# A change to a kernel

A Trainium2 kernel in raw Bass. Each change is traced through the code before it is run; then its result is given, and at the end why.

## The inputs

From the reference program:

~~~python
kernel_name = 'mk_flamingo_gated_d1_seqx_r8_3669c9'
~~~

The reference program's inputs, by name, type and shape:

~~~text
x: float32 [32, 128, 128]
ctx_1024: float32 [32, 120, 128]
mask_SxS2_ik0: int32 [128, 120]
g_xattn: float32 [1]
g_ffn: float32 [1]
L0_xattn_Wq: float32 [128, 128]
L0_xattn_bq: float32 [128]
L0_xattn_Wk: float32 [128, 128]
L0_xattn_bk: float32 [128]
L0_xattn_Wv: float32 [128, 128]
L0_xattn_bv: float32 [128]
L0_xattn_Wo: float32 [128, 128]
L0_xattn_bo: float32 [128]
L0_ffn_gate_w: float32 [128, 8]
L0_ffn_gate_b: float32 [8]
L0_ffn_w1: float32 [8, 128, 512]
L0_ffn_b1: float32 [8, 512]
L0_ffn_w2: float32 [8, 512, 128]
L0_ffn_b2: float32 [8, 128]
~~~

## The kernel

This version passes the check below. Parts that the changes do not touch are left out, as marked.

~~~python
from contextlib import ExitStack
import concourse.bass as bass
from concourse import mybir
F32 = mybir.dt.float32
F32R = mybir.dt.float32r
I32 = mybir.dt.int32
U32 = mybir.dt.uint32
ALU = mybir.AluOpType
ACT = mybir.ActivationFunctionType
AX_X = mybir.AxisListType.X
B, LQ, D = 32, 128, 128
LK = 120
# ... lines 13 to 15 left out
GB = 4
NG = B // GB
HG = 4
NHG = NH // HG
NP = GB * NHG
TOK = GB * LQ
KEYS = GB * LK
EPS = 1e-5
MASKED = -1e30
NR = GB * NG + 6
EXTRAS = {0: (("V", 0), ("C", 1)), 1: (("K", 1), ("PROJ", -1)),
          2: (("Z", 1), ("Q", 1)), 3: (("Z2", -1), ("GATE", -1))}
FIRST = ("C", "Z", "K", "Q", "V")
SB = (5, 1, 2)
NB = len(SB)
SB0 = [sum(SB[:b]) for b in range(NB)]
LAST = [SB0[b] + SB[b] for b in range(NB)]
TS = 256
TH = TS // 128
FULL = [(2 * n * TOK - NE * (TS - 1)) // TS for n in LAST[:-1]]
HS = 128
SINGLES = NE + 1
PAIRED = ((2 * NG * TOK + NE * (HS - 1)) // HS - SINGLES + 1) // 2
NTB = [n - b for n, b in zip(FULL + [PAIRED], [0] + FULL)] + [SINGLES]
UNIT = [TS] * NB + [HS]
NPH = len(NTB)
NTM = max(NTB)
CAP = NG * TOK
NJ = CAP // TS
ROWS = NE * CAP + NE * TS
W_B1 = FF + NC * D
W_B2 = W_B1 + NC
WROW = W_B2 + D
NW = 6
NZ = 6
ROUTE_1, ROUTE = 4, 17
R_COUNT = 10
R_POS = 13
NTAB = 12
ZW, Z_TOK, Z_EXP = D + 4, D, D + 1
NYO = 10
NDP = NYO + 6
TRASH = 2 + NDP * TS
UB = GB
NU = B // UB
SU = 2
LOADS = [(0, SU), (SU, UB)] + [(UB * u, UB * u + UB) for u in range(1, NU)]
STORES = [(UB * u, UB * u + UB) for u in range(NU - 1)] + [(B - UB, B - SU), (B - SU, B)]
BACK = 4
NPT = 8
ZROW = 8 * ZW
NIT = 48
LEAD = TH + 1
OPENING = ((-2, (0, 1)), (-1, (2,)))
CA = NC // TH
PAIRS = 4
DRAIN_PAIRS = {32: 4, 33: 3, 34: 2, 35: 3, 36: 2, 37: 2}
NEVER = 10 ** 6
def tile_order():
    pairs = NTB[NB - 1]
    run = -(-pairs // ((SINGLES + 1) // 2))
    order, single = [(b, i) for b in range(NB - 1) for i in range(NTB[b])], 0
    for i in range(pairs):
        order.append((NB - 1, i))
        if i % run == run - 1:
            two = range(single, min(single + 2, SINGLES))
            order += [(NB, c) for c in two]
            single += len(two)
    return order + [(NB, c) for c in range(single, SINGLES)]
TILES = tile_order()
NT = len(TILES)
def halves(n):
    return UNIT[TILES[n][0]] // HS
HALF = [(n, r) for n in range(NT) for r in range(halves(n))]
NH2 = len(HALF)
HALF0 = [HALF.index((n, 0)) for n in range(NT)] + [NH2]
SUBS = 2 * (NH2 + TH)
def round_plan():
    subs, k, j = {}, B, 0
    while j < SUBS and k < NR:
        n = 2 * DRAIN_PAIRS.get(k, PAIRS)
        subs[k] = list(range(j, min(j + n, SUBS)))
        j, k = j + n, k + 1
    return subs
PLAN = round_plan()
OPEN = B - 1
ROUND_OF = {j: k for k, js in PLAN.items() for j in js}
PLANNED = len(ROUND_OF)
BEHIND = {1 + n: key for n, key in enumerate([(0, 4)] + [(1, part) for part in range(5)])}
BEHIND.update({PLANNED // 2 + n: key for n, key in enumerate([(2, part) for part in range(5)] + [(3, part) for part in range(4)])})
BESIDE = {n: (NG - 3, 4 + n) for n in range(GB)}
BESIDE.update({6 + n: (NG - 2, n) for n in range(2 * GB)})
# ... lines 108 to 111 left out
STEPS = [o[0] for o in OPENING] + list(range(SUBS // 2))
STEP = {i: m for m, i in enumerate(STEPS)}
def rows_in(i):
    if i < 0:
        return dict(OPENING)[i]
    return (i + LEAD,) if i + LEAD < NH2 else ()
# ... lines 118 to 123 left out
ZT_THROUGH = [sum(1 for i in STEPS[:m + 1] if rows_in(i)) for m in range(len(STEPS))]
YO_THROUGH = [sum(1 for i in STEPS[:m + 1] if rows_out(i) is not None) for m in range(len(STEPS))]
H_THROUGH = [sum(len(chunks(i)) for i in range(a + 1)) for a in range(NH2)]
def send_plan():
    plan, sent = {}, 0
    for i in range(NH2 + TH):
        most = (i % 4 == 1) if i in BESIDE else 1 if i <= max(BESIDE) else 1 + (i % 3 == 0)
        made = max(i - TH + 1, 0)
        n = made - sent if i == NH2 + TH - 1 else min(most, made - sent)
# ... lines 133 to 155 left out
def riding(F):
    return ("RANK", F) not in ENTRY
# ... lines 158 to 162 left out
ENTRY = entry_order()
# ... lines 164 to 171 left out
def build(nc, x, ctx, mask, g_x, g_f, wq, bq, wk, bk, wv, bv, wo, bo, gate_w, gate_b, w1, b1, w2, b2,
          ident, sel, iota, hmask, out):
    with ExitStack() as es:
# ... lines 175 to 178 left out
        def sem(name):
            return es.enter_context(nc.semaphore(name))
        zs = nc.dram_tensor("zs", [ROWS, ZW], F32, kind="Internal").ap()
        res = nc.dram_tensor("res", [TRASH + 2 * B * LQ, D], F32, kind="Internal").ap()
        xd = nc.dram_tensor("xd", [B * LQ, D], F32, kind="Internal").ap()
        pwd = nc.dram_tensor("pwd", [B * LQ, 2], F32, kind="Internal").ap()
        wpk = nc.dram_tensor("wpk", [NE, 128, WROW], F32, kind="Internal").ap()
        b2d = nc.dram_tensor("b2d", [NE, D], F32, kind="Internal").ap()
        X = sb("X", [128, B, D])
        ctx_sb = sb("ctx_sb", [LK, B, D])
        I = sb("I", [128, 128])
# ... lines 190 to 219 left out
        wv_sb = sb("wv_sb", [128, D])
        bv_sb = sb("bv_sb", [128, 1])
        bvb = sb("bvb", [128, 128])
        wo_sb = sb("wo_sb", [128, D])
        bo_sb = sb("bo_sb", [128, D])
# ... lines 225 to 227 left out
        b2t = sb("b2t", [NE, D])
# ... lines 229 to 236 left out
        z1 = sb("z1", [128, GB, D])
# ... lines 238 to 250 left out
        xb = sb("xb", [128, GB, D])
# ... lines 252 to 290 left out
        yo = sb("yo", [128, NYO, TH, D])
# ... lines 292 to 295 left out
        yg = sb("yg", [128, 3, UB * 2 * D])
        pwt = sb("pwt", [128, B, 2])
        spare = sb("spare", [128, 1])
        Sb = [ps(f"S{g}") for g in range(NHG)]
        Tb = ps("T")
        Eb = ps("E")
        Ob = ps("O")
        Ub = ps("U")
# ... lines 304 to 317 left out
        zs_clear = sem("zs_clear")
        out_done = sem("out_done")
        prep_dve = sem("prep_dve")
        prep_pool = sem("prep_pool")
        tanh_done = sem("tanh_done")
        const_done = sem("const_done")
        bvo_ready = sem("bvo_ready")
        e_ready = sem("e_ready")
        e_free = sem("e_free")
        s_ready = sem("s_ready")
        s_free = sem("s_free")
        ln1_step = sem("ln1_step")
        rstd1_done = sem("rstd1_done")
        z1_done = sem("z1_done")
        max_done = sem("max_done")
        t_ready = sem("t_ready")
        pt_act = sem("pt_act")
        pt_dve = sem("pt_dve")
        pv_done = sem("pv_done")
        kb_done = sem("kb_done")
        kb_first = sem("kb_first")
        o_free = sem("o_free")
        orec_done = sem("orec_done")
        xb_done = sem("xb_done")
        ln2_step = sem("ln2_step")
        rstd2_done = sem("rstd2_done")
        z2_done = sem("z2_done")
        b2p_ready = sem("b2p_ready")
        route_step = sem("route_step")
        rank_read = sem("rank_read")
        ediff_done = sem("ediff_done")
        pw_step = sem("pw_step")
        table_step = sem("table_step")
        tot_read = sem("tot_read")
        used_step = sem("used_step")
        scat = [sem(f"scat{r}") for r in range(2)]
        w_in = [sem(f"w_in{r}") for r in range(NW)]
        z_in = [sem(f"z_in{r}") for r in range(NZ)]
        zt_done = sem("zt_done")
        u_ready = sem("u_ready")
        h_done = sem("h_done")
        y_ready = sem("y_ready")
        yo_done = sem("yo_done")
# ... lines 361 to 367 stand in the diff
        pwd_done = sem("pwd_done")
        pwt_in = sem("pwt_in")
        comb_done = sem("comb_done")
        block = es.enter_context(nc.Block())
        N_CONST = 16 * 9
        N_WPK = 16 * (NE + 3)
        X_PARTS = ((GB, 2 * GB), (2 * GB, B))
        C_PARTS = ((0, GB), (GB, 2 * GB), (2 * GB, B))
        def group_x(G):
            return X[:, G * GB:(G + 1) * GB, :]
        def batch_x(G, i):
            return X[:, G * GB + i, :]
        def bank(*key):
            return Sb[ENTRY[key]] if ENTRY[key] < NHG else Eb
        def ranked(eng, F):
            if riding(F):
                eng.wait_ge(rank_read, sum(1 for f in range(F + 1) if riding(f)))
            else:
                freed(eng, "RANK", F)
        def ready(eng, *key):
            eng.wait_ge(e_ready, ENTRY[key] + 1)
        def freed(eng, *key):
            eng.wait_ge(e_free, ENTRY[key] + 1)
        def copied(eng, n):
            if n >= 0 and n % NHG >= 2:
                eng.wait_ge(pt_act, 2 * (n // NHG) + n % NHG - 1)
            elif n >= 0:
                eng.wait_ge(pt_dve, 2 * (n // NHG) + n % NHG + 1)
        def t_bank(n):
            return Ub if in_u(n) else Tb
        def u_bank(a):
            return Tb if late_u(a) else Ub
        def y_bank(m):
            return Sb[m % 2]
        def sent(r, n):
            return 16 * sum(halves(m) for m in range(r, n, NYO))
        def stored(eng):
            for r in range(NYO):
                wait(eng, y_out[r], sent(r, NT))
        def table_ready(eng, ph):
            eng.wait_ge(table_step, NTAB * (ph + 1))
        def zt_part(q):
            return zT[:, q // 2 % 2, q % 2 * HS:q % 2 * HS + HS]
        def h_part(q):
            return slice(q % 2 * HS, q % 2 * HS + HS)
        def fetched(c0, c1):
            u = c0 // UB
            if u < 3:
                room = yg[:, u, :]
            elif u < 6:
                room = Kb[:].rearrange("p a j k -> p (a j k)")[:, (u - 3) * UB * 2 * D:(u - 2) * UB * 2 * D]
            else:
                room = (Q, OT)[u - 6][:].rearrange("p a t -> p (a t)")
            return room.rearrange("p (i k d) -> p i k d", k=2, d=D)[:, c0 - u * UB:c1 - u * UB, :, :]
        def loaded(eng, c):
# ... lines 423 to 428 stand in the diff
            sp.dma_start(I[:], ident).then_inc(in_id, 16)
            b0, b1_ = C_PARTS[0]
            sp.dma_start(ctx_sb[:, b0:b1_, :], ctx[b0:b1_].rearrange("b k d -> k b d")).then_inc(in_ctx[0], 16)
            sp.dma_start(mask_i[:], mask).then_inc(in_mask, 16)
            sp.dma_start(wv_sb[:], wv).then_inc(in_wv, 16)
            for dst, src in ((gx, g_x), (gf, g_f), (bo_sb, bo), (bg_sb, gate_b), (iota_sb, iota)):
                sp.dma_start(dst[:], src.partition_broadcast(128)).then_inc(in_const, 16)
            for dst, src in ((wo_sb[:], wo), (bv_sb[:], bv), (wg_sb[:], gate_w), (b2_sb[:], b2)):
                sp.dma_start(dst, src).then_inc(in_const, 16)
            for r, (b0, b1_) in enumerate(X_PARTS):
                sp.dma_start(X[:, b0:b1_, :], x[b0:b1_].rearrange("b q d -> q b d")).then_inc(in_x[r], 16)
                c0, c1 = C_PARTS[r + 1]
                sp.dma_start(ctx_sb[:, c0:c1, :], ctx[c0:c1].rearrange("b k d -> k b d")).then_inc(in_ctx[r + 1], 16)
            sp.wait_ge(prep_pool, 4)
            sp.dma_start(zs.rearrange("(p n r) d -> p n (r d)", p=128, r=ZROW // ZW),
                         zero[:].unsqueeze(1).broadcast_to((128, ROWS // 128 * ZW // ZROW, ZROW))).then_inc(zs_clear, 16)
            sp.dma_start(wpk[:, :, 0:FF], w1).then_inc(wpk_done, 16)
            for e in range(NE):
                sp.dma_start(wpk[e, :, FF:W_B1].rearrange("p (c d) -> p c d", c=NC),
                             w2[e].rearrange("(c p) d -> p c d", p=128)).then_inc(wpk_done, 16)
            sp.dma_start(wpk[:, :, W_B1:W_B2].rearrange("e p c -> p e c"),
                         b1.rearrange("p (e c) -> p e c", e=NE)).then_inc(wpk_done, 16)
            sp.wait_ge(b2t_done, 1)
            sp.dma_start(b2d, b2t[:]).then_inc(b2d_done, 16)
            sp.wait_ge(b2d_done, 16)
            sp.dma_start(wpk[:, :, W_B2:WROW].rearrange("e p d -> p e d"),
                         b2d.partition_broadcast(128)).then_inc(wpk_done, 16)
            def load_w(n):
                ph, i = TILES[n]
                wait(sp, yo_done, HALF0[max(n - NW + 1, 0)])
                if i == 0:
                    table_ready(sp, ph)
                e = sp.value_load(tab[0:1, ph, 1, i:i + 1], min_val=0, max_val=NE - 1)
                sp.dma_start(wbuf[:, n % NW, :], wpk[bass.ds(e, 1)].squeeze(0)).then_inc(w_in[n % NW], 16)
            def load_z(n):
                ph, i = TILES[n]
                if i == 0:
                    table_ready(sp, ph)
                    for q in range(2):
                        sp.wait_ge(scat[q], 16 * 2 * GB * ((LAST[min(ph, NB - 1)] + 1 - q) // 2))
                if n >= NZ:
                    sp.wait_ge(zt_done, ZT_THROUGH[STEP_OF_ROWS[HALF0[n - NZ + 1] - 1]])
                row = sp.value_load(tab[0:1, ph, 0, i:i + 1], min_val=0, max_val=ROWS - UNIT[ph])
                sp.dma_start(zin[:, n % NZ, 0:halves(n), :], zs[bass.ds(row, UNIT[ph])].rearrange("(h p) d -> p h d", p=128)
                             ).then_inc(z_in[n % NZ], 16)
            def load_results(n):
                c0, c1 = LOADS[n]
                sp.dma_start(fetched(c0, c1).rearrange("p i k d -> p (i k) d"),
                             res[TRASH:].rearrange("(p c) d -> p c d", p=LQ)[:, 2 * c0:2 * c1, :]).then_inc(yg_in[n], 16)
            def result(n):
                c0, c1 = STORES[n]
                sp.wait_ge(comb_done, c1 // SU)
                sp.dma_start(out.rearrange("b q d -> (b q) d").rearrange("(p c) d -> p c d", p=128)[:, c0:c1, :],
                             X[:, c0:c1, :]).then_inc(out_done, 16)
# ... lines 483 to 488 left out
            def load_x(n):
# ... lines 490 to 492 left out
                c = slice(n * B // BACK, (n + 1) * B // BACK)
                sp.dma_start(X[:, c, :], xd.rearrange("(p c) d -> p c d", p=128)[:, c, :]).then_inc(x_back, 16)
# ... lines 495 to 503 left out
            for n in range(NT):
# ... lines 505 to 519 left out
                if 5 <= n < 5 + BACK:
                    load_x(n - 5)
                elif n == 5 + BACK:
# ... lines 523 to 532 left out
        def _(pe):
            mm = nc.tensor.matmul
            def entry(*key):
                if ENTRY[key] >= len(FIRST):
                    pe.wait_ge(e_free, ENTRY[key])
                return bank(*key)
            def z_entry(G):
                a = entry("Z", G)
                pe.wait_ge(z1_done, G + 1)
                for i in range(GB):
                    last = nc.tensor.transpose(a[:, i * LQ:(i + 1) * LQ], z1[:, i, :], I[:])
                last.then_inc(e_ready, 1)
            def c_entry(G):
                a = entry("C", G)
                pe.wait_ge(in_ctx[min(G, 2)], 16)
                for i in range(GB):
                    last = nc.tensor.transpose(a[:, i * LK:(i + 1) * LK], ctx_sb[:, G * GB + i, :], I[0:LK, 0:LK])
                last.then_inc(e_ready, 1)
            def k_entry(G):
                a = entry("K", G)
                freed(pe, "C", G)
                mm(a[:, 0:KEYS], wk_sb[:].rearrange("p g r -> p (g r)"), cT[:], start=True, stop=True).then_inc(e_ready, 1)
            def q_entry(G):
                a = entry("Q", G)
                freed(pe, "Z", G)
                mm(a[:], wq_sb[:].rearrange("p g r -> p (g r)"), z1T[:], start=True, stop=True).then_inc(e_ready, 1)
            def v_entry(G):
                a = entry("V", G)
                freed(pe, "C", G)
                for i in range(GB):
                    last = mm(a[0:LK, i * D:(i + 1) * D], cT[:, i * LK:(i + 1) * LK], wv_sb[:], start=True, stop=True)
                last.then_inc(e_ready, 1)
            def add_mask(n):
                if n < NHG:
                    freed(pe, FIRST[n], 0)
                else:
                    pe.wait_ge(s_free, n - NHG + 1)
                mm(Sb[n % NHG][:, 0:HG * LK].rearrange("p (j k) -> p j k", j=HG), I_r[:],
                   mb_r[:].unsqueeze(1).broadcast_to((128, HG, LK)), start=True, stop=False)
            def scores(k):
# ... lines 573 to 577 left out
                for g in range(NHG):
                    r = slice(32 * g, 32 * g + 32)
                    mm(Sb[g][:, 0:HG * LK].rearrange("p (j k) -> p j k", j=HG), Q[r, G % 2, i * LQ:(i + 1) * LQ],
                       Kb[r, G % 2, :, i * LK:(i + 1) * LK], start=False, stop=True,
                       tile_position=(32 * g, 0)).then_inc(s_ready, 1)
            def transposes(n):
                pe.wait_ge(s_free, n + 1)
                copied(pe, prior_t(n))
                for j in range(HG):
                    last = nc.tensor.transpose(t_bank(n)[0:LK, j * LQ:(j + 1) * LQ], P[:, n % 4, j, :], I[:])
                last.then_inc(t_ready, 1)
            def values(k):
# ... lines 590 to 594 left out
                pe.wait_ge(o_free, k + 1)
                for g in range(NHG):
                    for j in range(HG):
                        mm(Ob[32 * j:32 * j + 32, 0:LQ], Vm[:, G % 2, i * HG + j, 32 * g:32 * g + 32],
                           PT[:, (NHG * k + g) % NPT, j * LQ:(j + 1) * LQ],
                           start=(g == 0), stop=(g == NHG - 1), tile_position=(0, 32 * j))
            def sums(k):
                for g in range(NHG):
                    for j in range(HG):
                        last = mm(Ob[32 * j:32 * j + 32, LQ:2 * LQ], oneV[:, g, :],
# ... lines 605 to 607 left out
                if F is not None:
                    last = ranks(F, Ob[:, 2 * LQ:512])
                last.then_inc(pv_done, 1)
            def proj_entry(G):
                a = entry("PROJ", G)
                pe.wait_ge(o_free, at(G, GB, GB) + 1)
                for i in range(GB):
                    last = mm(a[:, i * D:(i + 1) * D], OT[:, G % 2, i * LQ:(i + 1) * LQ], wo_sb[:], start=True, stop=True)
                last.then_inc(e_ready, 1)
            def z2_entry(F):
                a = entry("Z2", F)
                pe.wait_ge(z2_done, F + 1)
                for i in range(GB):
                    last = nc.tensor.transpose(a[:, i * LQ:(i + 1) * LQ], z2[:, F % 2, i, 0:D], I[:])
                last.then_inc(e_ready, 1)
            def gate_entry(F):
                a = entry("GATE", F)
                freed(pe, "Z2", F)
                for i in range(GB):
                    last = mm(a[:, i * NE:(i + 1) * NE], z2T[:, i * LQ:(i + 1) * LQ], wg_sb[:], start=True, stop=True)
                last.then_inc(e_ready, 1)
            def ranks(F, a):
                c0 = F * GB
                pe.wait_ge(route_step, at(F, ROUTE, R_COUNT))
                mm(a[:, 0:GB * NE], tri[:], Mh[:].rearrange("p i e -> p (i e)"), start=True, stop=False)
                last = mm(a[:, 0:GB * NE], ones[:], CU[:, c0:c0 + GB, :].rearrange("p i e -> p (i e)"), start=False,
                          stop=True)
                if F + 1 in LAST:
                    last = mm(a[:, GB * NE:(GB + 1) * NE], ones[:], CU[:, c0 + GB, :], start=True, stop=True)
# ... lines 637 to 642 left out
            def first_product(a):
                n, r = HALF[a]
                pe.wait_ge(w_in[n % NW], 16 * (n // NW + 1))
                pe.wait_ge(zt_done, ZT_THROUGH[STEP_OF_ROWS[HALF0[n + 1] - 1]])
                if a >= 2:
                    pe.wait_ge(h_done, H_THROUGH[a - 2])
# ... lines 649 to 654 left out
                for c, h in enumerate(chunks(a)):
                    last = mm(u_bank(a)[:, c * w:(c + 1) * w], wbuf[:, n % NW, h * 128:(h + 1) * 128],
                              rows, start=True, stop=True)
                last.then_inc(u_ready, 1)
            def y_step(i):
                m = STEP[i]
                y = y_bank(m)
                if m >= 2:
                    wait(pe, yo_done, YO_THROUGH[m - 2])
                    wait(pe, zt_done, ZT_THROUGH[m - 2])
                else:
                    pe.wait_ge(s_free, NHG * (B - 1) + m + 1)
                q = rows_out(i)
                if q is not None:
                    n = HALF[q][0]
                    pe.wait_ge(h_done, H_THROUGH[HALF0[n + 1] - 1])
                    for c in range(NC):
                        last = mm(y[:, 2 * 128:3 * 128], H[:, q // 2 % 2, c, h_part(q)],
                                  wbuf[:, n % NW, FF + c * D:FF + (c + 1) * D], start=(c == 0), stop=(c == NC - 1))
                for q in rows_in(i):
                    n, h = HALF[q]
                    c0 = 3 if i != OPENING[0][0] else 2 + q % 2
                    pe.wait_ge(z_in[n % NZ], 16 * (n // NZ + 1))
                    last = nc.tensor.transpose(y[:, c0 * 128:(c0 + 1) * 128], zin[:, n % NZ, h, 0:D], I[:])
                last.then_inc(y_ready, 1)
            def pair(keys):
                for j in keys:
# ... lines 682 to 684 left out
                    elif i < NH2:
                        first_product(i)
            def round_(k):
                ks = PLAN.get(k, [])
                old, new = 0 <= k - 1 < B, k + 1 < B
                first, second = entries_of(k)
                if first:
                    entries[first[0]](first[1])
                if old:
                    values(k - 1)
                    sums(k - 1)
                for g in range(NHG):
                    pair(ks[2 * g:2 * g + 2])
                    if new:
                        add_mask(NHG * (k + 1) + g)
                    if k < B:
                        transposes(NHG * k + g)
                    if g == 1 and second:
                        entries[second[0]](second[1])
                if k == 0:
                    pe.wait_ge(prep_dve, 16)
                    pe.wait_ge(b2t_done, 1)
                    mm(Ob[:, 0:D], bvb[:], wo_sb[:], start=True, stop=True).then_inc(bvo_ready, 1)
                if new:
                    scores(k + 1)
                if k == OPEN:
                    for i, _ in OPENING:
                        y_step(i)
            pe.wait_ge(in_id, 16)
            c_entry(0)
            z_entry(0)
            pe.wait_ge(in_wk, 16)
            k_entry(0)
            pe.wait_ge(prep_dve, 5)
            add_mask(0)
            add_mask(1)
            q_entry(0)
            add_mask(2)
            add_mask(3)
            scores(0)
            pe.wait_ge(in_wv, 16)
            v_entry(0)
            pe.wait_ge(in_const, N_CONST)
            nc.tensor.transpose(Ob[0:NE, D:2 * D], b2_sb[:], I[:]).then_inc(b2p_ready, 1)
# ... lines 729 to 734 stand in the diff
                act.wait_ge(max_done, n + 1)
                wait(act, t_ready, n - 3)
                a = Sb[n % NHG]
                for j in range(HG):
                    ins = nc.scalar.activation(P[:, n % 4, j, :], a[:, j * LK:(j + 1) * LK], ACT.Exp,
                                               bias=nmax[:, n % 4, j:j + 1])
                ins.then_inc(s_free, 1)
            def copy_pt(n):
                act.wait_ge(t_ready, n + 1)
                wait(act, pv_done, n // NHG - 1)
                nc.scalar.copy(PT[:, n % NPT, :], t_bank(n)[0:LK, :]).then_inc(pt_act, 1)
            def evict(name, G):
                key = (name, G)
                a = bank(*key)
                if name == "Z":
                    ready(act, *key)
                    nc.scalar.copy(z1T[:], a[:]).then_inc(e_free, 1)
                elif name == "V":
                    ready(act, *key)
                    if G < 2:
                        act.wait_ge(const_done, 3 + G)
                    nc.scalar.copy(Vm[:, G % 2, :, :].rearrange("p b (g c) -> p (b g) c", g=NHG)[:, :, 0:DK],
                                   a[0:LK, :].rearrange("p (h d) -> p h d", d=DK)).then_inc(e_free, 1)
                elif name == "C":
                    ready(act, *key)
                    nc.scalar.copy(cT[:], a[:, 0:KEYS]).then_inc(e_free, 1)
                elif name == "K":
                    ready(act, *key)
                    wait(act, kb_done, G)
                    nc.scalar.activation(Kt[:], a[:, 0:KEYS], ACT.Identity, bias=bkn[:, 0:1]).then_inc(e_free, 1)
                elif name == "Z2":
                    ready(act, *key)
                    nc.scalar.copy(z2T[:], a[:]).then_inc(e_free, 1)
                elif name == "Q":
                    ready(act, *key)
                    nc.scalar.activation(Q[:, G % 2, :], a[:], ACT.Identity, bias=bqn[:, 0:1]).then_inc(e_free, 1)
            def hidden(a):
                n = HALF[a][0]
                act.wait_ge(u_ready, a + 1)
                q = (HALF0[n + 1] - 1 if halves(n) == TH else a) - 2 * TH
                if q >= 0:
                    act.wait_ge(y_ready, STEP[q + TH] + 1)
                w = halves(n) * HS
                for c, h in enumerate(chunks(a)):
                    half = H[:, a // 2 % 2, h, :] if halves(n) == TH else H[:, a // 2 % 2, h, h_part(a)]
                    nc.scalar.activation(half, u_bank(a)[:, c * w:(c + 1) * w], ACT.Relu,
                                         bias=wbuf[:, n % NW, W_B1 + h:W_B1 + h + 1]).then_inc(h_done, 1)
            def pair(keys):
                for j in keys:
                    if j % 2 == 0 and j // 2 < NH2:
                        hidden(j // 2)
            def round_(k):
# ... lines 787 to 796 left out
                if k == 0:
# ... lines 798 to 802 left out
                    nc.scalar.copy(b2t[:], Ob[0:NE, D:2 * D]).then_inc(b2t_done, 1)
# ... lines 804 to 832 left out
            for c0 in range(0, B, SU):
                loaded(act, c0)
                for c in range(c0, c0 + SU):
                    second = fetched(c, c + 1)[:, 0, 1, :]
                    ins = nc.scalar.activation(second, second, ACT.Copy, scale=weight(c, 1))
                ins.then_inc(weighed, 1)
        @block.gpsimd
        def _(pool):
            def rstd(mv, r, done, G):
                nc.gpsimd.tensor_tensor(r[:, 0, :], mv[:, :, 1], eps4[:], ALU.add).then_inc(done, 1)
                pool.wait_ge(done, at(G, 2, 1))
                nc.gpsimd.tensor_tensor(r[:, 1, :], r[:, 0, :], mhalf4[:], ALU.pow).then_inc(done, 1)
            def normalise(dst, G, mv, r, done, r_done, batches=range(GB)):
                pool.wait_ge(r_done, at(G, 2, 2))
                for i in batches:
                    ins = nc.gpsimd.tensor_scalar(dst[:, i, :], batch_x(G, i), mv[:, i, 0:1], r[:, 1, i:i + 1],
                                                  ALU.subtract, ALU.mult)
                if batches[-1] == GB - 1:
                    ins.then_inc(done, 1)
            def masked_keys(G, heads):
# ... lines 853 to 856 left out
                for j in heads:
                    ins = nc.gpsimd.tensor_scalar(Kb[:, G % 2, j, :], Kt[:], hm[:, j:j + 1], None, ALU.mult)
                if heads[-1] == HG - 1:
                    ins.then_inc(kb_done, 1)
            def residual_base(G):
                if G >= 1:
                    freed(pool, "PROJ", G - 1)
                nc.gpsimd.tensor_tensor(xb[:], group_x(G), bo_sb[:].unsqueeze(1).broadcast_to((128, GB, D)),
                                        ALU.add).then_inc(xb_done, 1)
# ... lines 866 to 881 left out
            def scatter_out(i):
# ... lines 883 to 886 left out
                pool.wait_ge(yo_done, q + 1)
# ... lines 888 to 909 left out
            def rows(F):
                if 0 <= F < NG:
# ... lines 912 to 915 left out
                    normalise(z2[:, F % 2, :, 0:D], F, mv2[:], rstd2[:], z2_done, rstd2_done)
# ... lines 917 to 954 left out
            nc.gpsimd.iota(it_i[:], pattern=[[1, NIT]], base=0, channel_multiplier=0).then_inc(prep_pool, 1)
            nc.gpsimd.iota(tri_i[:], pattern=[[1, 128]], base=0, channel_multiplier=-1).then_inc(prep_pool, 1)
            nc.gpsimd.iota(tok_i[:], pattern=[[2 * LQ, B]], base=TRASH, channel_multiplier=2)
            nc.gpsimd.iota(own_i[:], pattern=[[128, NDP * TH]], base=2, channel_multiplier=1).then_inc(prep_pool, 1)
            nc.gpsimd.memset(Vm[:, 0, :, :], 0.0).then_inc(const_done, 1)
            nc.gpsimd.memset(CU[:, 0, :].bitcast(F32), 0.0)
            nc.gpsimd.memset(z2[:, :, :, D:ZW], 0.0)
# ... lines 962 to 973 left out
            nc.gpsimd.tensor_scalar(Kb[:, 0, 0, :], Kt[:], hm[:, 0:1], None, ALU.mult).then_inc(kb_done, 1)
# ... lines 975 to 979 left out
            pool.wait_ge(o_free, 1)
            for k in range(B + 1):
                round_(k)
            for i in range(NH2 + TH):
                drain(i)
        @block.vector
        def _(dve):
# ... lines 987 to 999 left out
            def row_max(n):
                dve.wait_ge(s_ready, n + 1)
                if n >= 4:
                    dve.wait_ge(s_free, n - 3)
                v.tensor_reduce(nmax[:, n % 4, :], Sb[n % NHG][:, 0:HG * LK].rearrange("p (j k) -> p j k", j=HG),
# ... lines 1005 to 1009 left out
            def slots(F, a):
                ins = v.tensor_tensor(pe8[:], a[:, 0:GB * NE].rearrange("p (i e) -> p i e", i=GB),
                                      ebase[:].unsqueeze(1).broadcast_to((128, GB, NE)), ALU.add)
                if F + 1 in LAST:
                    ins = v.tensor_scalar(tot[:], a[:, GB * NE:(GB + 1) * NE],
                                          float(-HS if F + 1 == NG else 1 - TS), None, ALU.add)
                return ins
            def unload(k):
                dve.wait_ge(pv_done, k + 1)
                G, i = divmod(k, GB)
                v.reciprocal(orec[:], Ob[:, LQ:2 * LQ]).then_inc(orec_done, 1)
                F = rank_with(k)
                if F is not None:
                    slots(F, Ob[:, 2 * LQ:512]).then_inc(rank_read, 1)
# ... lines 1024 to 1026 left out
                v.tensor_tensor(OT[:, G % 2, i * LQ:(i + 1) * LQ], Ob[:, 0:LQ], orec[:], ALU.mult).then_inc(o_free, 1)
            def residual(G):
                ready(dve, "PROJ", G)
                dve.wait_ge(xb_done, G + 1)
                v.tensor_tensor(group_x(G), bank("PROJ", G)[:].rearrange("p (i d) -> p i d", i=GB), xb[:],
                                ALU.add).then_inc(e_free, 1)
            def route(F, part):
# ... lines 1034 to 1039 left out
                if part == 0:
                    ready(dve, "GATE", F)
                    v.tensor_tensor(gs[:], bank("GATE", F)[:, 0:GB * NE].rearrange("p (i e) -> p i e", i=GB),
                                    bg_sb[:].unsqueeze(1).broadcast_to((128, GB, NE)),
                                    ALU.add).then_inc(e_free, 1)
# ... lines 1045 to 1057 left out
                elif part == 2:
                    dve.wait_ge(route_step, at(F, ROUTE, ROUTE_1))
                    c0 = F * GB
# ... lines 1061 to 1064 left out
                    then(v.tensor_tensor(Mh[:], hot[:, F, 0, :, :], hot[:, F, 1, :, :], ALU.add))
                    for i in range(GB):
                        then(v.tensor_tensor(CU[:, c0 + i + 1, :], CU[:, c0 + i, :].bitcast(F32),
                                             Mh[:, i, :].bitcast(F32), ALU.add))
                    assert count[0] == R_COUNT
                elif part == 3:
                    ready(dve, "RANK", F)
                    slots(F, bank("RANK", F)).then_inc(e_free, 1)
                elif part == 4:
                    ranked(dve, F)
                    then(v.tensor_tensor(pm[:], hot[:, F, :, :, :], pe8[:].unsqueeze(1).broadcast_to((128, 2, GB, NE)), ALU.mult))
                    then(v.tensor_reduce(posf[:, F, :, :], pm[:], AX_X, ALU.add))
# ... lines 1077 to 1081 left out
                else:
                    dve.wait_ge(ediff_done, F + 1)
                    then(v.tensor_scalar(esum[:], ediff[:], 1.0, None, ALU.add))
                    then(v.reciprocal(prec[:], esum[:]))
                    then(v.tensor_scalar(pw[:, F, :, 0], prec[:], tf[:, 0:1], None, ALU.mult))
                    then(v.tensor_tensor(pw[:, F, :, 1], pw[:, F, :, 0], ediff[:], ALU.mult), False)
                    assert count[0] == ROUTE
            def table(b, part):
# ... lines 1090 to 1096 left out
                if part == 0:
                    if b < NB:
# ... lines 1099 to 1103 left out
                        then(v.tensor_reduce(all8[:], tcmp[:], AX_X, ALU.add))
                    else:
                        v.scalar_tensor_tensor(odd8[:], all8[:], float(TS), tot[:], ALU.mult, ALU.subtract).then_inc(tot_read, 1)
# ... lines 1107 to 1109 left out
                        then(v.scalar_tensor_tensor(all8[:], all8[:], 2.0, odd8[:], ALU.mult, ALU.add))
                elif part == 1:
                    then(v.tensor_tensor(nt8[:], all8[:], used[:, 0:NE], ALU.subtract), False)
                    then(v.tensor_tensor(g8[:], all8[:], used[:, 1:NE + 1], ALU.subtract))
                    then(v.tensor_tensor(tend[:], upto[:], nt8[:].unsqueeze(1).broadcast_to((128, NE, NE)), ALU.mult))
                    then(v.tensor_reduce(end8[:], tend[:], AX_X, ALU.add))
                    assert count[0] == 5
                elif part == 2:
                    then(v.tensor_tensor(icmp[:, 0:nt, :], end8[:].unsqueeze(1).broadcast_to((128, nt, NE)),
                                         it[:, 0:nt].unsqueeze(2).broadcast_to((128, nt, NE)), ALU.is_le))
                    then(v.tensor_tensor(imul[:, 0:nt, :], icmp[:, 0:nt, :], g8[:].unsqueeze(1).broadcast_to((128, nt, NE)),
                                         ALU.mult), False)
                    then(v.tensor_reduce(exf[:, b, 0:nt], icmp[:, 0:nt, :], AX_X, ALU.add))
                    then(v.tensor_reduce(stf[:, 0:nt], imul[:, 0:nt, :], AX_X, ALU.add))
                    assert count[0] == 9
                elif part == 3:
                    then(v.scalar_tensor_tensor(rowa[:, 0:nt], exf[:, b, 0:nt], float(CAP // UNIT[b]), it[:, 0:nt], ALU.mult, ALU.add))
                    v.tensor_scalar(tab[:, b, 1, 0:nt], exf[:, b, 0:nt], float(NE - 1), None, ALU.min)
                    then(v.scalar_tensor_tensor(rowt[:, 0:nt], rowa[:, 0:nt], first[:, b:b + 1], stf[:, 0:nt], ALU.add,
                                                ALU.subtract))
                    then(v.tensor_scalar(tab[:, b, 0, 0:nt], rowt[:, 0:nt], float(UNIT[b]), float(ROWS - UNIT[b]), ALU.mult,
                                         ALU.min), False)
                    assert count[0] == NTAB
                else:
                    def kept(ins, n):
                        ins.then_inc(used_step, 1)
                        dve.wait_ge(used_step, 5 * b + n)
                    kept(v.tensor_tensor(st8[:], end8[:], nt8[:], ALU.subtract), 1)
                    kept(v.tensor_scalar(left8[:], st8[:], -1.0, float(nt), ALU.mult, ALU.add), 2)
                    kept(v.scalar_tensor_tensor(left8[:], left8[:], 0.0, nt8[:], ALU.max, ALU.min), 3)
                    kept(v.tensor_tensor(used[:, 0:NE], used[:, 0:NE], left8[:], ALU.add), 4)
                    if b < NB - 1:
                        kept(v.tensor_scalar(first[:, b + 1:b + 2], used[:, 0:1], 1.0, None, ALU.add), 5)
                    else:
                        kept(v.tensor_scalar(used[:, 0:NE], used[:, 0:NE], float(TH), None, ALU.mult), 5)
                        kept(v.tensor_scalar(first[:, NB:NB + 1], used[:, 0:1], float(TH), None, ALU.add), 6)
            def y_step(i):
                m = STEP[i]
                y = y_bank(m)
                dve.wait_ge(y_ready, m + 1)
                rows = rows_in(i)
                if rows:
                    n, h = HALF[rows[-1]]
                    hs = halves(n)
                    if rows[0] == HALF0[n]:
                        b, c = TILES[n]
                        v.scalar_tensor_tensor(dsum[:, n % NDP, 0:hs], zin[:, n % NZ, 0:hs, Z_EXP], exf[:, b, c:c + 1],
                                               zin[:, n % NZ, 0:hs, Z_TOK], ALU.not_equal, ALU.add).then_inc(dsum_done, 1)
                    if h == hs - 1:
                        dve.wait_ge(dsum_done, n + 1)
                        v.tensor_tensor(dpos[:, n % NDP, 0:hs], dsum[:, n % NDP, 0:hs], own[:, n % NDP, 0:hs], ALU.max)
                    if rows[0] >= 2 * TH:
                        dve.wait_ge(u_ready, HALF0[HALF[rows[-1] - 2 * TH][0] + 1])
                    if len(rows) == 2:
                        ins = v.tensor_copy(zT[:, rows[0] // 2 % 2, :], y[:, 2 * 128:4 * 128])
                    else:
                        ins = v.tensor_copy(zt_part(rows[0]), y[:, 3 * 128:4 * 128])
                    ins.then_inc(zt_done, 1)
                q = rows_out(i)
                if q is not None:
                    n, h = HALF[q]
                    wait(dve, y_out[n % NYO], sent(n % NYO, n))
                    v.tensor_tensor(yo[:, n % NYO, h, :], y[:, 2 * 128:3 * 128], wbuf[:, n % NW, W_B2:WROW],
                                    ALU.add).then_inc(yo_done, 1)
            def step(keys):
                for j in keys:
                    if j % 2:
                        y_step(j // 2)
                        if j // 2 in BEHIND:
# ... lines 1179 to 1191 stand in the diff
                ins.then_inc(prep_dve, 1)
                if needed:
                    dve.wait_ge(prep_dve, done[0])
            def round_(k):
                ks = PLAN.get(k, [])
                G, p = divmod(k, GB)
                first, second = entries_of(k)
                if k < B:
                    for g in range(NHG):
                        row_max(NHG * k + g)
                if k == 0:
                    dve.wait_ge(in_const, N_CONST)
                    dve.wait_ge(tanh_done, 2)
                    made(v.tensor_scalar(wo_sb[:], wo_sb[:], tx[:, 0:1], None, ALU.mult), False)
                    made(v.tensor_scalar(bo_sb[:], bo_sb[:], tx[:, 0:1], None, ALU.mult), False)
                    made(v.tensor_scalar(bvb[:], one_f[:], bv_sb[:, 0:1], None, ALU.mult), False)
                if first and first[0] in taken:
                    taken[first[0]](first[1])
                if 0 <= k - 1 < B:
                    unload(k - 1)
                if k < B:
                    copy_pt(NHG * k)
                    copy_pt(NHG * k + 1)
                if k == 0:
                    dve.wait_ge(bvo_ready, 1)
                    v.scalar_tensor_tensor(bo_sb[:], Ob[:, 0:D], mtmp[:, 3:4], bo_sb[:], ALU.mult, ALU.add).then_inc(o_free, 1)
                    dve.wait_ge(in_x[0], 16)
                    stats(stat1, mv1[:, 1], 1, ln1_step)
                step(ks[1:2])
                if k == B + 2:
                    dve.wait_ge(rstd2_done, 2 * NG)
                    dve.wait_ge(scat[(NG - 1) % 2], 16 * 2 * GB * ((NG - 1) // 2))
                    for i in range(GB):
                        ins = v.tensor_scalar(z2[:, (NG - 1) % 2, i, 0:D], batch_x(NG - 1, i), mv2[:, i, 0:1],
                                              rstd2[:, 1, i:i + 1], ALU.subtract, ALU.mult)
                    ins.then_inc(z2_done, 1)
                step(ks[3:4])
                if second and second[0] in taken:
                    taken[second[0]](second[1])
                if p == 0 and 0 <= G - 2 < NG:
                    route(G - 2, 2)
                if p == 1 and 0 <= G - 2 < NG and G >= NG - 1:
                    route(G - 2, 4)
# ... lines 1235 to 1264 left out
            dve.wait_ge(in_begin, 16)
            isq = 1.0 / float(DK) ** 0.5
            stats(stat1, mv1[:, 0], 0, ln1_step)
            dve.wait_ge(in_id, 16)
            made(v.tensor_copy(I_r[:], I[:]), False)
            dve.wait_ge(in_wq, 16)
            made(v.tensor_scalar(wq_sb[:], wq_sb[:], isq, None, ALU.mult), False)
            dve.wait_ge(in_b, 32)
            for g in range(NHG):
                r = slice(32 * g, 32 * g + 32)
                v.tensor_scalar(bqn[r, :], bq_raw[r, g:g + 1], isq, None, ALU.mult)
                ins = v.tensor_copy(bkn[r, :], bk_raw[r, g:g + 1])
            made(ins)
            dve.wait_ge(rstd1_done, 2)
            for i in range(GB):
                ins = v.tensor_scalar(z1[:, i, :], batch_x(0, i), mv1[:, 0, i, 0:1], rstd1[:, 0, 1, i:i + 1], ALU.subtract, ALU.mult)
            ins.then_inc(z1_done, 1)
            dve.wait_ge(in_mask, 16)
            made(v.tensor_scalar(mbias[:], mask_i[:], 0.0, MASKED, ALU.is_equal, ALU.mult))
            made(v.tensor_copy(mb_r[:], mbias[:]), False)
            freed(dve, "K", 0)
            dve.wait_ge(in_hm, 16)
            for j in range(1, HG):
                ins = v.tensor_scalar(Kb[:, 0, j, :], Kt[:], hm[:, j:j + 1], None, ALU.mult)
            ins.then_inc(kb_first, 1)
            made(v.tensor_reduce(mtmp[:, 0:1], mbias[:], AX_X, ALU.max))
            made(v.tensor_scalar(mtmp[:, 1:2], mtmp[:, 0:1], 0.0, None, ALU.is_equal))
            made(v.reciprocal(mtmp[:, 2:3], mtmp[:, 1:2]))
            made(v.tensor_tensor(mtmp[:, 3:4], mtmp[:, 1:2], mtmp[:, 2:3], ALU.mult), False)
            dve.wait_ge(prep_pool, 3)
            v.memset(one_f[:], 1.0)
            v.tensor_copy(tokf[:], tok_i[:])
            v.tensor_copy(own[:].rearrange("p n h -> p (n h)"), own_i[:])
            made(v.tensor_copy(it[:], it_i[:]))
            made(v.tensor_copy(ones[:], one_f[:]), False)
            made(v.tensor_scalar(tri[:], tri_i[:], 0.0, None, ALU.is_gt), False)
            v.memset(first[:], 1.0)
            v.memset(used[:], 0.0)
            v.tensor_scalar(ebase[:], it[:, 0:NE], float(CAP), float(TS), ALU.mult, ALU.add)
            v.tensor_scalar(jt[:], it[:, 0:NJ], float(TS), None, ALU.mult)
            made(v.tensor_tensor(upto[:], it[:, 0:NE].unsqueeze(1).broadcast_to((128, NE, NE)),
                                 it[:, 0:NE].unsqueeze(2).broadcast_to((128, NE, NE)), ALU.is_le))
            for k in range(NR):
# ... lines 1308 to 1314 stand in the diff
           L0_xattn_Wv, L0_xattn_bv, L0_xattn_Wo, L0_xattn_bo, L0_ffn_gate_w, L0_ffn_gate_b, L0_ffn_w1,
           L0_ffn_b1, L0_ffn_w2, L0_ffn_b2):
    import numpy as np
    import concourse.bacc as bacc
    from concourse.bass_utils import run_bass_kernel_spmd
    r = np.arange(128)
    rows = np.stack([(4 * (r // 8 % 4) + g) * DK + r % DK for g in range(NHG)])
    def stacked(w):
        return np.ascontiguousarray(np.transpose(np.asarray(w)[rows], (2, 0, 1)))
    def stacked_bias(b):
        return np.ascontiguousarray(np.asarray(b)[rows].T)
    sel = np.zeros((2 * NE, NE, 128), np.float32)
    sel[np.arange(NE), np.arange(NE)] = 1
    sel[NE + np.arange(NE), np.arange(NE)] = 1
    hmask = (r[:, None] // 8 % 4 == np.arange(HG)[None, :]).astype(np.float32)
    c = np.ascontiguousarray
    a = np.asarray
    arrays = {
        "x": c(x), "ctx": c(ctx_1024), "mask": c(mask_SxS2_ik0), "g_x": c(g_xattn), "g_f": c(g_ffn),
        "wq": stacked(L0_xattn_Wq), "bq": stacked_bias(L0_xattn_bq),
        "wk": stacked(L0_xattn_Wk), "bk": stacked_bias(L0_xattn_bk),
        "wv": c(a(L0_xattn_Wv).T), "bv": c(a(L0_xattn_bv).reshape(D, 1)),
        "wo": c(a(L0_xattn_Wo).T), "bo": c(L0_xattn_bo),
        "gate_w": c(L0_ffn_gate_w), "gate_b": c(L0_ffn_gate_b),
        "w1": c(L0_ffn_w1), "b1": c(a(L0_ffn_b1).reshape(NE * NC, 128).T),
        "w2": c(L0_ffn_w2), "b2": c(a(L0_ffn_b2).T),
        "ident": np.eye(128, dtype=np.float32), "sel": sel, "iota": np.arange(NE, dtype=np.float32),
        "hmask": hmask,
    }
    nc = bacc.Bacc("TRN2", target_bir_lowering=False, num_devices=1)
    named, args = {}, []
    for name, v in arrays.items():
        named[f"in_{name}"] = v
        args.append(nc.dram_tensor(f"in_{name}", v.shape, mybir.dt.from_np(v.dtype), kind="ExternalInput").ap())
    out = nc.dram_tensor("out_0", (B, LQ, D), F32, kind="ExternalOutput").ap()
    build(nc, *args, out)
    res = run_bass_kernel_spmd(nc, [named], core_ids=[0])
    return res.results[0]["out_0"]
~~~

## The check

Each version is built for the chip and then run in the instruction-level simulator with its race detector on. The run must end, and the outputs must be finite and agree with the reference within bounds. A version can fail by a data race, a semaphore race, a deadlock, NaN or inf, wrong values, a read of memory that it has not written, or a refusal by the build. The simulator fills memory that was never written with NaN and refuses most reads of bytes that still belong to an earlier tile. The race detector takes semaphore waits and drains, with what follows from them, as order. Queue order serves between TensorE's matmuls and transposes, except in the row-tile case below; on another engine it does not order a compute instruction's write after an earlier compute instruction's read, whatever the distance. It also counts as data races, when nothing orders them, two engines on one PSUM bank and 32-partition quadrant, reads included; two matmuls from different row tiles of one tiling mode into one bank and quadrant; and two Pool instructions in which different Q7 cores both read or both write the same 16 partitions, the cores being counted from each operand's start partition. A wait on an engine's compute instruction covers its earlier compute instructions. Most reads of SBUF or PSUM bytes last written under another tensor's name are refused, padding included.

## Change 1, to the kernel above

~~~diff
--- before.py
+++ after.py
@@ -361,7 +361,7 @@
         dsum_done = sem("dsum_done")
         y_out = [sem(f"y_out{r}") for r in range(NYO)]
         yg_in = [sem(f"yg_in{r}") for r in range(len(LOADS))]
-        comb_first = sem("comb_first")
+        summed = sem("summed")
         weighed = sem("weighed")
         xd_done = sem("xd_done")
         x_back = sem("x_back")
@@ -423,6 +423,8 @@
             eng.wait_ge(yg_in[next(n for n, (c0, c1) in enumerate(LOADS) if c0 <= c < c1)], 16)
         def weight(c, k):
             return pwt[:, c, k:k + 1]
+        def sum_bank(c):
+            return (Sb[2], Sb[3], Eb, Ob, Ub, Tb, Sb[0], Sb[1])[c // UB]
         @block.sync
         def _(sp):
             sp.dma_start(X[:, 0:GB, :], x[0:GB].rearrange("b q d -> q b d")).then_inc(in_begin, 16)
@@ -729,6 +731,22 @@
             for k in range(NR):
                 round_(k)
             pair(range(PLANNED, SUBS))
+            pe.wait_ge(x_back, 16 * BACK)
+            pe.wait_ge(s_free, NHG * B)
+            pe.wait_ge(e_free, len(ENTRY))
+            pe.wait_ge(o_free, B + 1)
+            for u in range(NU):
+                if u == 4:
+                    pe.wait_ge(h_done, H_THROUGH[NH2 - 1])
+                if u == 6:
+                    pe.wait_ge(yo_done, NH2)
+                    pe.wait_ge(zt_done, ZT_THROUGH[-1])
+                mm(sum_bank(u * UB)[:], I[:], X[:, u * UB:(u + 1) * UB, :].rearrange("p i d -> p (i d)"), start=True, stop=False)
+            for c in range(0, B, SU):
+                pe.wait_ge(weighed, c // SU + 1)
+                i = c % UB
+                mm(sum_bank(c)[:, i * D:(i + SU) * D].rearrange("p (i d) -> p i d", d=D), I[:], fetched(c, c + SU)[:, :, 1, :],
+                   start=False, stop=True).then_inc(summed, 1)
         @block.scalar
         def _(act):
             def exps(n):
@@ -1179,13 +1197,12 @@
                             table(*BEHIND[j // 2])
             def combine(c0):
                 loaded(dve, c0)
+                dve.wait_ge(summed, c0 // SU + 1)
                 for c in range(c0, c0 + SU):
-                    v.scalar_tensor_tensor(X[:, c, :], fetched(c, c + 1)[:, 0, 0, :], weight(c, 0), X[:, c, :],
-                                           ALU.mult, ALU.add).then_inc(comb_first, 1)
-                dve.wait_ge(comb_first, c0 + SU)
-                dve.wait_ge(weighed, c0 // SU + 1)
-                v.tensor_tensor(X[:, c0:c0 + SU, :], X[:, c0:c0 + SU, :], fetched(c0, c0 + SU)[:, :, 1, :],
-                                ALU.add).then_inc(comb_done, 1)
+                    i = c % UB
+                    ins = v.scalar_tensor_tensor(X[:, c, :], fetched(c, c + 1)[:, 0, 0, :], weight(c, 0),
+                                                 sum_bank(c)[:, i * D:(i + 1) * D], ALU.mult, ALU.add)
+                ins.then_inc(comb_done, 1)
             done = [0]
             def made(ins, needed=True):
                 done[0] += 1
@@ -1308,7 +1325,6 @@
                 round_(k)
             step(range(PLANNED, SUBS))
             dve.wait_ge(pwt_in, 16)
-            dve.wait_ge(x_back, 16 * BACK)
             for c0 in range(0, B, SU):
                 combine(c0)
 def kernel(x, ctx_1024, mask_SxS2_ik0, g_xattn, g_ffn, L0_xattn_Wq, L0_xattn_bq, L0_xattn_Wk, L0_xattn_bk,
~~~

### Trace

1. The hunks in order.
- Semaphore `comb_first` is replaced by `summed`.
- New `sum_bank(c)` maps `c // UB` = 0..7 to Sb[2], Sb[3], Eb, Ob, Ub, Tb, Sb[0], Sb[1].
- TensorE tail: waits on `x_back`, `s_free`, `e_free`, `o_free`, `h_done`, `yo_done`, `zt_done`; eight identity matmuls put X into the banks with `start=True, stop=False`; sixteen more add `fetched(c, c + SU)[:, :, 1, :]` with `start=False, stop=True` and raise `summed`.
- `combine` waits on `summed`, reads `sum_bank(c)` as its second tensor, writes `X[:, c, :]`, raises `comb_done`. The `comb_first` and `weighed` waits on VectorE go.
- The VectorE wait on `x_back` goes.

2. Shapes and operands. UB = GB = 4, NU = 8, SU = 2, D = 128. A first matmul writes 4 × 128 = 512 fp32 columns, one 2 KiB bank. A second writes 256 columns, viewed `[128, 2, 128]`. Its moving operand `[:, :, 1, :]` is `[128, 2, 128]` with middle step 256 elements, inside the partition row. `mm(Ob[:, 0:D], bvb[:], wo_sb[:], ...)` is of the same kind; the operands here are SBUF, the output fp32 PSUM, both legal for TensorE. For u = 3..7 the room is a view of `Kb`, `Q` or `OT`; their dtypes are declared in lines left out, so the pairing with `I` cannot be checked. In `combine`, one tensor input is in PSUM, the most that the Trainium skill, page PSUM — Partial Sum Buffer, allows VectorE. Start partitions are all 0.

3. Accumulation. Each bank gets one `start=True` matmul over all 128 partitions and 512 columns, so all bits are set. Trip c = 0 adds to Sb[2] columns 0:256, c = 2 adds to Sb[2] columns 256:512. The same page states that `last_mm` leaves the bits alone, so the c = 2 add still accumulates. No later `start=True` lands on these banks. The value is X + w1·second from PSUM plus w0·first on VectorE, the same sum as before.

4. Can the new TensorE waits be met?
- `x_back`: `load_x` runs BACK = 4 times, 16 each, 64. VectorE waited on this value before.
- `s_free`: `exps(n)` adds 1, with n up to NHG·B − 1, so NHG·B. `y_step` already waits NHG·(B−1)+m+1, which is consistent.
- `o_free`: one at k == 0 plus 32 from `unload`, 33 = B + 1.
- `e_free`: one per entry, `len(ENTRY)`, by `freed` waiting `ENTRY[key] + 1`.
- `h_done`, `yo_done`, `zt_done`: the final totals `H_THROUGH[NH2-1]`, NH2, `ZT_THROUGH[-1]`.
All wait for final counts, so no other mix of increments meets them. None of those producers depends on `summed`. `weighed` comes from ScalarE after `loaded(act, c0)`, which needs no tail TensorE work in the printed lines. No cycle shows.

5. Is each bank free before its first matmul?
- Sb[2], Sb[3]: last read by `exps`, covered by `s_free`; `row_max` precedes it through `max_done`.
- Eb: `e_free` at its total.
- Ob: the last `unload` read carries `o_free`, covering the earlier reciprocal and `slots`.
- Ub, Tb: `hidden` reads covered by `h_done` at u == 4. The `copy_pt` reads precede `values`, whose waits are partly left out; TensorE already rewrote these banks in `first_product`.
- Sb[0], Sb[1]: `y_step` on VectorE, covered by `yo_done` and `zt_done` at u == 6.
These close.

6. X. TensorE reads it after `x_back` = 64. VectorE writes `X[:, c, :]` after `summed`; all eight X-reading matmuls come earlier on TensorE than any `summed` increment, and a wait covers earlier instructions. So the dropped `x_back` wait follows through `summed`. The write no longer reads X, so `comb_first` is not needed. `result(n)` still waits `comb_done >= c1 // SU`, one increment per `combine`, 16 in all.

7. The fetched rows. TensorE reads the second half after `weighed >= c // SU + 1`, which covers ScalarE's scaling and, through `loaded(act, c0)`, the DMA. VectorE reads the first half after `loaded(dve, c0)`. Each region is loaded once. Closed.

8. Does VectorE read a bank while TensorE still writes it? Run the loops.
- TensorE c = 0: waits `weighed >= 1`, writes Sb[2][:, 0:256], `summed` = 1.
- TensorE c = 2: waits only `weighed >= 2`, writes Sb[2][:, 256:512], `summed` = 2.
- VectorE `combine(0)`: waits `summed >= 0 // 2 + 1 = 1`, reads Sb[2][:, 0:128] and [:, 128:256].
`c // UB` is 0 for both c = 0 and c = 2, so these are one bank, all four quadrants. Is the c = 2 matmul before the read? VectorE waits for 1, not 2, so no. Is it after the read? TensorE has no wait on `comb_done`; `weighed` comes from ScalarE, whose printed loop waits only on `loaded(act, c0)`. LOADS[1] = (2, 4) is issued by `load_results` with no printed wait on `comb_done`. Nothing orders the pair.

9. The columns are disjoint, but the page on PSUM says a different address in the same bank and quadrant still collides, and the check counts two engines on one bank and quadrant as a data race. The middle trip repeats it: `combine(12)` waits `summed >= 7` and reads Ob[:, 0:256] while c = 14 writes Ob[:, 256:512]. The last is `combine(28)`, `summed >= 15`, on Sb[1] against c = 30. Odd trips such as `combine(2)` wait for the last write to their bank and are safe. Eight unordered pairs exist.

10. Semaphore `summed`: one engine, 16 increments in matmul order, waits 1..16. Sound.

11. Weighing. Values, counts and the earlier bank users close. The unordered TensorE write and VectorE read on one bank is absent from no schedule, since the waits never order it; it is first met at `combine(0)` against the c = 2 matmul on Sb[2]. A build refusal over operand dtypes would come earlier, but the printed lines do not show one. The forecast is a data race by PSUM bank conflict.

Verdict before the run: it fails with a data race (chance of passing: 6 in 100).

### Result

The version failed with a data race.

~~~text
PsumBankConflict: PSUM bank conflict (core 0): DVE READ(S2) and the earlier PE WRITE(S2) both use PSUM bank 2, partitions 0-31, and nothing orders them: the earlier instruction is PE instruction #2546 and engine DVE is only synchronized with PE instructions through #2545.
Prior Instruction I-5075 :  PE Matmult wait:S[weighed]>=2 out=[dt.float32@S2_set+256:[[512, 128], [1, 256]]] in=[dt.float32@yg_set+640:[[3072, 128], [256, 2], [1, 128]], dt.float32@I_set:[[128, 128], [1, 128]]] start_tensor_calc=False stop_tensor_calc=True tile_size=(128, 128) tile_position=(0, 0)  update:S[summed]++1
Current Instruction I-9346 : DVE TensorScalarPtr wait:S[summed]>=1 out=[dt.float32@X_set:[[4096, 128], [1, 128]]] in=[dt.float32@yg_set:[[3072, 128], [1, 128]], dt.float32@pwt_set:[[64, 128], [1, 1]], dt.float32@S2_set:[[512, 128], [1, 128]]] op0=AluOpType.mult reverse0=False op1=AluOpType.add reverse1=False apply_transpose=False is_tensor_scalar_addr=False is_scalar_tensor_tensor=True is_tensor_tensor_scan=False negate_second_output=False 
~~~

## Trying a fix

Steps 8 and 9 found this fault. PE instruction #2546 is the c = 2 matmul, which waits `weighed` >= 2 and writes S2+256; the DVE read waits only `summed` >= 1, so DVE is synchronized through #2545. Each `combine` must wait for its bank's second sum.

~~~diff
--- before.py
+++ after.py
@@ -1198,5 +1198,5 @@
             def combine(c0):
                 loaded(dve, c0)
-                dve.wait_ge(summed, c0 // SU + 1)
+                dve.wait_ge(summed, (c0 // UB + 1) * (UB // SU))
                 for c in range(c0, c0 + SU):
                     i = c % UB
~~~

Both trips of a bank now wait for 2, 4, ..., 16, so each VectorE read follows the last TensorE write to that bank; all eight pairs close. The final wait equals the sixteen increments. The printed TensorE and ScalarE tails never wait for `comb_done`, so waiting for one more sum should make no cycle. The first eight matmuls already ran. What remains is a left-out wait or a later hazard that this first fault hid. Chance of passing: 91 in 100.

The patched version stopped with an error in the simulator.

~~~text
RuntimeError: I-5075: start=False matmul into S2 outside an open accumulation group in that PSUM bank (none started, already stopped, or the data belongs to another group): missing start=True?
~~~

### A second try, on top of the first

The bank conflict is no longer reported, and a second fault that it hid now shows. I-5075 is the c = 2 matmul of the first message, at S2+256. The bank's group opens with the `start=True, stop=False` matmul of X over 512 columns. The c = 0 matmul adds columns 0:256 with `stop=True`, which closes the group for the bank. The c = 2 matmul then comes with `start=False` and finds no open group. Step 3 followed only the written-bits, which survive a stop; the simulator also follows the group. All eight banks have this pair, because `start=False, stop=True` stands in a loop of step SU over banks of UB batches. One repair is to stop each group once, at its last addition. One matmul per bank over the same 512 columns as the first does so and leaves no columns of an unfinished group for VectorE to read.

~~~diff
--- before.py
+++ after.py
@@ -743,8 +743,7 @@
                     pe.wait_ge(zt_done, ZT_THROUGH[-1])
                 mm(sum_bank(u * UB)[:], I[:], X[:, u * UB:(u + 1) * UB, :].rearrange("p i d -> p (i d)"), start=True, stop=False)
-            for c in range(0, B, SU):
-                pe.wait_ge(weighed, c // SU + 1)
-                i = c % UB
-                mm(sum_bank(c)[:, i * D:(i + SU) * D].rearrange("p (i d) -> p i d", d=D), I[:], fetched(c, c + SU)[:, :, 1, :],
+            for c in range(0, B, UB):
+                pe.wait_ge(weighed, (c + UB) // SU)
+                mm(sum_bank(c)[:].rearrange("p (i d) -> p i d", d=D), I[:], fetched(c, c + UB)[:, :, 1, :],
                    start=False, stop=True).then_inc(summed, 1)
         @block.scalar
@@ -1198,5 +1197,5 @@
             def combine(c0):
                 loaded(dve, c0)
-                dve.wait_ge(summed, (c0 // UB + 1) * (UB // SU))
+                dve.wait_ge(summed, c0 // UB + 1)
                 for c in range(c0, c0 + SU):
                     i = c % UB
~~~

Each bank now gets one start and one stop over the same 512 columns, so every group is open when added to and closed when read. `weighed` is waited for at 2, 4, ..., 16, its total; `summed` rises eight times and is waited for at 1 to 8, after the bank's last write. The moving operand stays inside one room of `fetched`. The adds to and reads of the later banks and the write of X have not been reached by the check, which is the remaining risk. Chance of passing: 88 in 100.

The patched version passed the check.

The pass bears out the refusal's cause as well as the waits. The patched version was not run on a chip. The patch cures both faults and keeps X and the scaled rows summed in PSUM. It gives up overlap: the first `combine` now needs `weighed >= 2`, so both opening loads, and `combine` runs no longer alternate with the two adds of their bank. Stopping only each bank's later add was another place to mend, untested.

## Why change 1 failed

Two rules decide. The check counts two engines on one bank and quadrant as a race. The Trainium skill, page PSUM — Partial Sum Buffer, agrees: disjoint columns of one bank and quadrant still collide, raising `PSUM_COLLISION` with mostly wrong reads. A chip would be harmed when the two overlap (not run). Before the change nothing could collide here: the old `combine` added in SBUF only.

The simulator also takes a stop on a matmul over all 128 partitions, as here, as closing the group for its whole bank, and refuses a later `start=False` matmul that finds no open group there. On trn2 the same page gives the stop flag no observable effect, so this second fault belongs to the check.

The trace in hindsight. Steps 8 and 9 decided the first fault, and their count of eight pairs holds. Step 3 is right for the written-bits, but it did not follow the open group, and that missed the second fault. Step 2 left the dtypes of `Kb`, `Q` and `OT` to left-out lines; the patched version was built and passed, so step 11's refusal doubt is settled. Step 4 took the `s_free`, `e_free` and `h_done` totals, and step 5 the `copy_pt` cover of Ub and Tb, partly from left-out lines; the patched version keeps those waits and the same eight banks, and passed. Step 8's remark on `load_results` also leaned on left-out call sites.

To carry over. When a change has TensorE fill a PSUM bank in pieces for another engine to read, list which trips map to each bank. Check that every read is ordered after each earlier write to the same bank and 32-partition quadrant, and that each later write there is ordered after the read, even where the columns are disjoint. Where one `start=True` opens the group for several pieces over the same partitions, check also that only the last addition stops it; pieces that each have their own start and stop are separate groups.
